# A change to a kernel

A Trainium2 kernel in raw Bass. Each change is traced through the code before it is run; then its result is given, and at the end why.

## The inputs

From the reference program:

~~~python
kernel_name = 'mk_hybrid_d1_jaxref_r4_208a9e'
~~~

The reference program's inputs, by name, type and shape:

~~~text
L0_attn_a_x: float32 [4, 2048, 256]
L0_attn_a_w_qkv: float32 [256, 768]
L0_attn_a_w_proj: float32 [256, 256]
L0_attn_a_b_proj: float32 [256]
L0_attn_b_Wq: float32 [256, 256]
L0_attn_b_Wk: float32 [256, 256]
L0_attn_b_Wv: float32 [256, 256]
L0_attn_b_Wo: float32 [256, 256]
L0_ffn_CB: float32 [256, 256]
L0_ffn_SCB: float32 [256]
L0_ffn_bias: float32 [256]
~~~

## The kernel

This version passes the check below. Parts that the changes do not touch are left out, as marked.

~~~python
from contextlib import ExitStack, contextmanager
import numpy as np
import concourse.bass as bass
from concourse import mybir
F32 = mybir.dt.float32
BF16 = mybir.dt.bfloat16
ALU = mybir.AluOpType
ACT = mybir.ActivationFunctionType
AX = mybir.AxisListType.X
P = 128
B, S, C = 4, 2048, 256
H, D = 16, 16
HG = 4
NG = H // HG
STEPS = B * NG
KC = C // P
QG = 4
GW = S // QG
TG = GW // P
NT = S // P
WIN = 32
WQ = 64
# ... lines 23 to 28 stand in the diff
NEG = -1e30
LOWEST = -3e38
EPS = 1e-5
BUFS = 3
LOOPS = (STEPS - 1) // BUFS
Q_BLOCKS = [(0, 2, 0), (0, 2, 2), (2, 1, 4), (0, 1, 5)]
K_BLOCKS = [(0, 1, 0), (0, 1, 1), (1, 1, 2), (1, 1, 3), (0, 1, 4), (2, 1, 5)]
ROW_LOADS = len(Q_BLOCKS) + len(K_BLOCKS)
# ... lines 37 to 45 stand in the diff
    causal_q[:, GW - P:] = causal_kq.T
    kk = np.arange(P + 2 * WIN)[None, :]
    qq = np.arange(P)[:, None]
    mid = (kk - qq >= 0) & (kk - qq <= 2 * WIN)
    first, last = mid & (kk >= WIN), mid & (kk < P + WIN)
# ... lines 51 to 54 left out
    mid = (k - qq >= 0) & (k - qq <= 2 * WIN)
    first, last = mid & (k >= WIN), mid & (k < P - WIN)
# ... lines 57 to 60 left out
    idx = np.arange(S, dtype=f)
    scale = (f(1.0) / (np.power(f(10000.0), np.arange(0, D, 2, dtype=f) / f(D)) + np.finfo(f).eps)).astype(f)
# ... lines 63 to 69 stand in the diff
    def __init__(self, nc, ctx, first_sem, tag):
        self.nc, self.ctx, self.first_sem, self.tag, self.sems = nc, ctx, first_sem, tag, []
    def sb(self, name, shape, dt=F32):
        return self.ctx.enter_context(self.nc.sbuf_tensor(f"{self.tag}_{name}", shape, dt))
    def ps(self, name, shape):
        return self.ctx.enter_context(self.nc.psum_tensor(f"{self.tag}_{name}", shape, F32))
    def sem(self, name):
        s = self.ctx.enter_context(self.nc.semaphore(f"{self.tag}_{name}", num=self.first_sem + len(self.sems)))
        self.sems.append(s)
        return s
# ... lines 80 to 84 left out
def setup_phase(nc, dram, con, w):
    with ExitStack() as ctx:
# ... lines 87 to 90 left out
        turned = [m.ps(f"turned{k}", [P, 512]) for k in range(KC)]
        with nc.Block() as block:
# ... lines 93 to 112 left out
                dve.tensor_copy(w["ident_b"][:], w["ident"][:]).then_inc(done, 1)
                for k in range(KC):
                    dve.wait_ge(cb_turned, k + 1)
                    dve.tensor_copy(w["ffn"][:, k, :], turned[k][:, 0:C]).then_inc(done, 1)
            @block.tensor
            def _(pe):
                pe.wait_ge(loaded, 16 * 11)
                pe.wait_ge(cb_scaled, KC)
                for k in range(KC):
                    for n in range(KC):
                        last = pe.transpose(turned[k][:, n * P:(n + 1) * P], cb[:, n, k * P:(k + 1) * P], w["ident"][:])
# ... lines 124 to 130 stand in the diff
        X = m.sb("X", [P, NT, C])
        stats = m.sb("stats", [P, TG, 6])
# ... lines 133 to 136 left out
        xn = m.sb("xn", [P, 2, TG, C])
        t_bank = [m.ps(f"t_bank{k}", [P, GW]) for k in range(KC)]
        y_bank = [m.ps(f"y_bank{k}", [P, 2, C]) for k in range(2)]
        x_in = [m.sem(f"x_in{g}") for g in range(QG)]
        x_out = m.sem("x_out")
        consts_in, power_set = m.sem("consts_in"), m.sem("power_set")
        stats_done, mv_done, var_done, rstd_done = (m.sem(n) for n in ("stats_done", "mv_done", "var_done", "rstd_done"))
# ... lines 144 to 164 stand in the diff
                pos_sb = m.sb("pos", [P, S])
            if windows:
                v_pairs = [[(WQ * u, u) for u in (2 * p, 2 * p + 1)] for p in range(NW // 2)]
                ready = lambda g: [p for p in range(NW // 2) if min(QG - 1, (WQ * (2 * p + 1) + P - PAD - 1) // GW) == g]
# ... lines 169 to 190 left out
        def slots():
            for t in range(QG + len(stages) - 1):
                for n in reversed(range(len(stages))):
                    if 0 <= t - n < QG:
# ... lines 195 to 201 stand in the diff
                n += per.get(s, 0)
                if (s, gg) == (stage, g):
                    return n
        def biased_by(stage, g):
# ... lines 206 to 211 stand in the diff
                with nc.Block() as block:
                    yield b, block
                m.barrier_and_clear()
        with batches() as (b, block):
            @block.sync
            def _(sp):
                x_src, x_dst = src(b), dst(b) if dst else None
# ... lines 219 to 226 stand in the diff
                    if stage in ("project", "ffn"):
                        n_y += 2
                    if dst and stage == last_add:
                        sp.wait_ge(y_added, n_y)
                        sp.dma_start(x_dst[:, g * TG:(g + 1) * TG, :], X[:, g * TG:(g + 1) * TG, :]).then_inc(x_out, 16)
                        n_out += 1
                    if stage == "qkv":
                        for which in range(2):
                            for oc in range(2):
                                sp.wait_ge(low_done, n_qk + 1)
                                sp.wait_ge(mid_done, n_qk + 1)
                                sp.wait_ge(hi_done, n_qk + 1)
# ... lines 239 to 245 stand in the diff
                            for i, (_, u) in enumerate(v_pairs[p]):
                                sp.dma_start(scr["v"][b, :, :, u, :].rearrange("h p c -> p h c"),
                                             v_rows[:, n_v % 2, i].rearrange("p (g j) c -> p g (j c)", g=NG)
                                             ).then_inc(v_out[n_v % 2], 16)
                            n_v += 1
# ... lines 251 to 258 stand in the diff
                n_norm = n_y = n_qk = 0
                for stage, g in slots():
                    tiles = range(g * TG, (g + 1) * TG)
# ... lines 262 to 272 left out
                    if stage in norms:
# ... lines 274 to 277 left out
                        if n_norm:
                            dve.wait_ge(rstd_done, n_norm)
                        for i, t in enumerate(tiles):
                            dve.bn_stats(stats[:, i, :], X[:, t, :]).then_inc(stats_done, 1)
                        dve.wait_ge(stats_done, TG * (n_norm + 1))
                        for i in range(TG):
                            dve.bn_aggr(mv[:, i, :], stats[:, i, :]).then_inc(mv_done, 1)
# ... lines 285 to 319 stand in the diff
            def _(pool):
                n_norm = 0
# ... lines 322 to 328 left out
                for stage, g in slots():
                    if stage in norms:
# ... lines 331 to 337 left out
                        if stage == "norm_f":
                            pool.wait_ge(xn_done, TG * n_norm)
                            for t in range(g * TG, (g + 1) * TG):
                                last = pool.tensor_tensor(X[:, t, :], X[:, t, :], w["b_ffn"][:], ALU.add)
                            last.then_inc(biased, 1)
                    if stage == "qkv":
# ... lines 344 to 362 stand in the diff
                            else:
                                out = xT_q[:, k, PAD + g * GW:PAD + (g + 1) * GW]
                            act.activation(out, t_bank[k][:], ACT.Copy).then_inc(turned_out, 1)
                            n_turn += 1
# ... lines 367 to 378 stand in the diff
                            if n_v >= 2:
                                act.wait_ge(v_out[n_v % 2], 32 * (n_v // 2))
                            act.activation(v_rows[:, n_v % 2, :, :, 0:D],
                                           v_bank[n_v % 2][:].rearrange("p u (h d) -> p u h d", h=H),
                                           ACT.Copy).then_inc(v_copied, 1)
                            n_v += 1
# ... lines 385 to 394 stand in the diff
                            values(p)
            @block.tensor
            def _(pe):
                n_norm = n_turn = n_y = n_qk = n_v = 0
                def rows_product(n, lhs, weights):
                    for i in range(2):
                        for k in range(KC):
                            last = pe.matmul(y_bank[n % 2][:, i, :], lhs(i, k), weights[:, k, :],
                                             start=(k == 0), stop=(k == KC - 1))
# ... lines 404 to 415 stand in the diff
                        for i in range(2):
                            if n_y >= 2:
                                pe.wait_ge(y_added, n_y - 1)
# ... lines 419 to 435 stand in the diff
                            nonlocal n_v
                            if n_v >= 2:
                                pe.wait_ge(v_copied, n_v - 1)
# ... lines 439 to 445 left out
                        for i in range(4):
                            if n_qk >= 2:
                                pe.wait_ge(f_done, n_qk - 1)
                            for k in range(KC):
                                last = pe.matmul(qk_bank[n_qk % 2][:], w[w_qkv][:, k, i * P:(i + 1) * P],
                                                 xT_q[:, k, PAD + g * GW:PAD + (g + 1) * GW],
# ... lines 452 to 458 stand in the diff
def attention_phase(nc, con, w, scr, tag, windows, score_scale):
    KW = P + 2 * WIN
# ... lines 461 to 465 left out
    U = len(units)
    last_unit = {g: max(u for u in range(U) if units[u][0] == g) for g in range(QG)}
# ... lines 468 to 475 left out
    jobs_at = [[i for i in range(len(jobs)) if unit_of[i] == u] for u in range(U)]
    group_jobs = [sum(1 for x in jobs if x[0] <= g) for g in range(QG)]
    max_end = [unit_of[group_jobs[g] - 1] for g in range(QG)]
    with ExitStack() as ctx:
        m = Memory(nc, ctx, w["first_sem"], tag)
        QA = m.sb("QA", [P, BUFS, HG, SP_], BF16)
        KA = m.sb("KA", [P, BUFS, HG, SP_], BF16)
        VT = NW if windows else NT
# ... lines 484 to 497 stand in the diff
            mask_q = m.sb("mask_q", [P, 3, 2 * KW], BF16)
        else:
            mask_f = m.sb("mask_f", [P, P])
            mask_k = m.sb("mask_k", [P, P], BF16)
            mask_q = m.sb("mask_q", [P, GW])
            junk = m.sb("junk", [P, 2, GW], BF16)
        s_bank = m.ps("s_bank", [P, 2, 2, GW])
        m_bank = [m.ps(f"m_bank{i}", [P, GW]) for i in range(2)]
        o_bank = m.ps("o_bank", [P, GW])
        x_bank = m.ps("x_bank", [P, GW])
        setup, set_in = m.sem("setup"), m.sem("set_in")
        qk_in = [m.sem(f"qk_in{k}") for k in range(BUFS)]
        v_in = [m.sem(f"v_in{k}") for k in range(BUFS)]
        low_kept = m.sem("low_kept")
        low_in = [[m.sem(f"low_in{k}{g}") for g in range(QG)] for k in range(BUFS)]
        out_done = [m.sem(f"out_done{i}") for i in range(2)]
        s_done, exp_done, pv_done = m.sem("s_done"), m.sem("exp_done"), m.sem("pv_done")
# ... lines 515 to 521 stand in the diff
                    src = scr["qk"][which].rearrange("o h p d s -> (o h) (p d) s")
                    src = src[bass.ds(step * HG, HG), first * D:(first + n) * D, :]
                    sp.dma_start(dst[row * D:(row + n) * D, buf, :, PAD:PAD + S],
                                 src.rearrange("j r s -> r j s")).then_inc(arrived, 16)
        def load_v(sp, step, buf, arrived):
            src = scr["v"].rearrange("b g p u c -> (b g) p u c")[bass.ds(step, 1)]
            sp.dma_start(V[:, buf].rearrange("p u j c -> p (u j c)"),
                         src.rearrange("o p u c -> (o p) (u c)")).then_inc(arrived, 16)
# ... lines 530 to 554 stand in the diff
                dve.memset(o_bank[:], 0.0).then_inc(setup, 1)
                dve.wait_ge(setup, 4)
            @block.gpsimd
            def _(pool):
                for X in (QA, KA):
                    pool.memset(X[:, :, :, 0:PAD], 0.0).then_inc(low_done, 1)
# ... lines 561 to 565 left out
        def part_of_program(steps, loads, block, exp=True, first_max=0):
            K = len(steps)
# ... lines 568 to 586 left out
            def _(sp):
                n_low = n_out = 0
                for k in range(K):
# ... lines 590 to 595 left out
                    for u in range(U + 2):
                        for g in range(QG):
                            if has_max[k] and max_end[g] + 1 == u:
# ... lines 599 to 603 left out
                                sp.dma_start(QA[ROWS:ROWS + PARTS, max_buf[k], :, PAD + g * GW:PAD + (g + 1) * GW],
                                             kept).then_inc(low_in[k][g], 16)
# ... lines 606 to 616 stand in the diff
                        sp.wait_ge(qk_in[k], 16 * ROW_LOADS)
                        sp.wait_ge(v_in[k], 16)
                    if has_max[k]:
                        for g in range(QG):
# ... lines 621 to 660 stand in the diff
                    buf = exp_buf[k]
                    pe.wait_ge(exp_done, 2 * n_pv + 2)
# ... lines 663 to 679 left out
                def maxima(k, i):
                    nonlocal n_job
                    g, j, t, c, n = jobs[i]
                    buf = max_buf[k]
                    if n_job >= 2:
                        pe.wait_ge(m_free, n_job - 1)
                    bank = m_bank[n_job % 2]
                    q_tile = lambda t: QA[0:ROWS, buf, j, PAD + t * P:PAD + (t + 1) * P]
                    if windows:
                        v = 0 if t == 0 else 2 if t == QT - 2 else 1
                        pe.matmul(bank[:, 0:n], w["ident_b"][:], mask_q[:, v, :], start=True, stop=False)
                        for x in range(2):
                            last = pe.matmul(bank[:, x * KW:(x + 1) * KW], q_tile(t + x),
                                             KA[0:ROWS, buf, j, (t + x) * P:(t + x) * P + KW], start=False, stop=(x == 1))
                    else:
                        last = pe.matmul(bank[:, 0:n], q_tile(t), KA[0:ROWS, buf, j, PAD + c * GW:PAD + c * GW + n],
                                         start=True, stop=True)
                    last.then_inc(m_done, 1)
                    n_job += 1
# ... lines 699 to 724 stand in the diff
                                pe.transpose(x_bank[0:HG * TG, 0:P], top[:, g].rearrange("p j t -> p (j t)"),
                                             w["ident"][:]).then_inc(top_turned, 1)
            @block.scalar
            def _(act):
                n_half = n_pv = 0
                for k in range(K):
                    for u in range(U + 2):
                        if exp and u < U:
                            off = units[u][3]
                            for half in range(2):
# ... lines 735 to 737 left out
                                act.activation(probs[:, n_pv % 2, 2 * half:2 * half + 2, off:GW],
                                               s_bank[:, n_half % 2, :, off:GW], ACT.Exp,
                                               scale=score_scale).then_inc(exp_done, 1)
                                n_half += 1
                            n_pv += 1
                        for g in range(QG):
                            if exp and last_unit[g] + 1 == u:
# ... lines 745 to 752 stand in the diff
                                act.wait_ge(top_turned, n + 1)
                                if n >= 1:
                                    act.wait_ge(split_2, n)
                                act.activation(low[:], x_bank[0:HG * TG, 0:P], ACT.Copy, scale=-1.0).then_inc(low_done, 1)
            @block.vector
            def _(dve):
                n_job = 0
                for k in range(K):
                    for u in range(U + 3):
                        if has_max[k] and u < U:
                            for i in jobs_at[u]:
# ... lines 764 to 778 left out
                                if group_jobs[g] == i + 1:
                                    dve.wait_ge(m_free, n_job)
                                    if k:
                                        dve.wait_ge(top_turned, (k - 1) * QG + g + 1)
                                    dve.tensor_reduce(top[:, g], part[:, :, g * TG:(g + 1) * TG, :], AX,
                                                      ALU.max).then_inc(top_done, 1)
# ... lines 785 to 794 stand in the diff
                    for u in range(U + 2):
                        for g in range(QG):
                            n = k * QG + g
                            if has_max[k] and max_end[g] + 1 == u:
                                half = low_parts[:, n % 2]
                                pool.wait_ge(low_done, n + 1)
                                if n >= 2:
                                    pool.wait_ge(low_kept, 16 * (n - 1))
                                pool.tensor_copy(half[:, 0, :], low[:]).then_inc(split_1, 1)
                                pool.wait_ge(split_1, n + 1)
                                pool.tensor_tensor(rest[:], low[:], half[:, 0, :], ALU.subtract).then_inc(split_2, 1)
                                pool.wait_ge(split_2, n + 1)
                                pool.tensor_copy(half[:, 1, :], rest[:]).then_inc(split_3, 1)
# ... lines 808 to 820 stand in the diff
                for n in range(2):
# ... lines 822 to 839 left out
def program(nc, dram, con, out):
    with ExitStack() as ctx:
        def sb(name, shape, dt=F32):
            return ctx.enter_context(nc.sbuf_tensor(name, shape, dt))
        with nc.semaphore("lowest_free") as lowest:
            first_sem = lowest.num
        w = {"first_sem": first_sem, "qkv_a": sb("qkv_a", [P, KC, 3 * C]), "qkv_b": sb("qkv_b", [P, KC, 3 * C]),
             "proj_a": sb("proj_a", [P, KC, C]), "proj_b": sb("proj_b", [P, KC, C]), "ffn": sb("ffn", [P, KC, C]),
             "b_proj": sb("b_proj", [P, C]), "b_ffn": sb("b_ffn", [P, C]),
             "ident": sb("ident", [P, P]), "ident_b": sb("ident_b", [P, P], BF16)}
        x2 = nc.dram_tensor("x2", (B, S, C), F32, kind="Internal").ap()
        qk = [nc.dram_tensor(n, (B * 2, H // 2, PARTS, D, S), BF16, kind="Internal").ap() for n in ("q_parts", "k_parts")]
# ... lines 852 to 862 stand in the diff
        attention_phase(nc, con, w, {"qk": qk, "v": v_w, "attn": attn, "low": low}, "window", True, D ** -0.5)
# ... lines 864 to 870 left out
def kernel(**inputs):
# ... lines 872 to 876 left out
    arrays, dram, con = {}, {}, {}
    for short, name in _INS.items():
        a = _np.ascontiguousarray(inputs[name])
        arrays[f"in_{short}"] = a
        dram[short] = nc.dram_tensor(f"in_{short}", a.shape, _mybir.dt.from_np(a.dtype), kind="ExternalInput").ap()
    for name, a in constants().items():
        arrays[f"const_{name}"] = a
        con[name] = nc.dram_tensor(f"const_{name}", a.shape, _mybir.dt.from_np(a.dtype), kind="ExternalInput").ap()
# ... lines 885 to 888 left out
~~~

## The check

Each version is built for the chip and then run in the instruction-level simulator with its race detector on. The run must end, and the outputs must be finite and agree with the reference within bounds. A version can fail by a data race, a semaphore race, a deadlock, NaN or inf, wrong values, a read of memory that it has not written, or a refusal by the build. The simulator fills memory that was never written with NaN and refuses most reads of bytes that still belong to an earlier tile.

## Change 1, to the kernel above

~~~diff
--- before.py
+++ after.py
@@ -23,6 +23,7 @@
 NW = S // WQ
 PAD = WIN
 SP_ = S + 2 * PAD
+RING = 4
 PARTS = 3
 ROWS = 6 * D
 VW = D + 1
@@ -37,9 +38,6 @@
 def constants():
     f = np.float32
     ident = np.eye(P, dtype=f)
-    spread = np.zeros((P, P), f)
-    for j in range(HG):
-        spread[32 * j + D, 32 * j:32 * j + 32] = 1.0
     k, q = np.arange(P)[:, None], np.arange(P)[None, :]
     causal_kq = np.where(k > q, NEG, 0.0).astype(f)
     causal_q = np.zeros((P, GW), f)
@@ -63,7 +61,7 @@
     ang = (idx[:, None] * scale[None, :]).astype(f)
     pos = np.stack([np.sin(ang), np.cos(ang)], -1).reshape(S, D).astype(f)
     pos_t = np.ascontiguousarray(np.tile(pos.T, (P // D, 1)))
-    return {"ident": ident, "spread": spread, "causal_kq": causal_kq, "causal_q": causal_q,
+    return {"ident": ident, "causal_kq": causal_kq, "causal_q": causal_q,
             "win_q": np.ascontiguousarray(win_q.reshape(P, -1)), "win_k": np.ascontiguousarray(win_k.reshape(P, -1)),
             "pos_t": pos_t}
 class Memory:
@@ -124,7 +122,7 @@
                     last.then_inc(cb_turned, 1)
         m.barrier_and_clear()
 def token_phase(nc, dram, con, w, scr, tag, src, dst, attn_in, w_proj, b_proj, has_ffn, w_qkv, pos, windows):
-    stages = (["project"] if w_proj is not None else []) + (["norm_f", "ffn"] if has_ffn else []) + (
+    stages = (["turn_a", "project"] if w_proj is not None else []) + (["norm_f", "ffn"] if has_ffn else []) + (
         ["norm_q", "qkv"] if w_qkv is not None else [])
     with ExitStack() as ctx:
         m = Memory(nc, ctx, w["first_sem"], tag)
@@ -144,21 +142,22 @@
         xn_done, turned, turned_out = m.sem("xn_done"), m.sem("turned"), m.sem("turned_out")
         y_done, y_added, biased = m.sem("y_done"), m.sem("y_added"), m.sem("biased")
         if w_proj is not None:
-            at = m.sb("at", [P, KC, S])
+            at = m.sb("at", [P, NG, NT, HG * D])
+            xT_a = m.sb("xT_a", [P, KC, GW])
             at_in = [m.sem(f"at_in{g}") for g in range(QG)]
         if has_ffn:
             xT_f = m.sb("xT_f", [P, KC, GW])
         if w_qkv is not None:
             xT_q = m.sb("xT_q", [P, KC, SP_])
-            F = m.sb("F", [P, 2, GW])
-            R = m.sb("R", [P, 2, GW])
-            parts = m.sb("parts", [P, 2, PARTS, GW], BF16)
+            F = m.sb("F", [P, RING, GW])
+            R = m.sb("R", [P, RING, GW])
+            parts = m.sb("parts", [P, RING, PARTS, GW], BF16)
             v_rows = m.sb("v_rows", [P, 2, 2, H, VW])
             qk_bank = [m.ps(f"qk_bank{k}", [P, GW]) for k in range(2)]
             v_bank = [m.ps(f"v_bank{k}", [P, 2, C]) for k in range(2)]
             qk_done, f_done, hi_done, rest_done, mid_done, low_done = (
                 m.sem(n) for n in ("qk_done", "f_done", "hi_done", "rest_done", "mid_done", "low_done"))
-            parts_out = [m.sem(f"parts_out{i}") for i in range(2)]
+            parts_out = [m.sem(f"parts_out{i}") for i in range(RING)]
             v_done, v_copied = m.sem("v_done"), m.sem("v_copied")
             v_out = [m.sem(f"v_out{i}") for i in range(2)]
             if pos:
@@ -195,7 +194,7 @@
                         yield stages[n], t - n
         norms = [s for s in stages if s.startswith("norm")]
         Y = {"project": 2, "ffn": 2}
-        TURN = {"norm_f": KC, "norm_q": KC}
+        TURN = {"turn_a": KC, "norm_f": KC, "norm_q": KC}
         def upto(per, stage, g):
             n = 0
             for s, gg in slots():
@@ -206,6 +205,7 @@
             if stage == "project":
                 return g + 1
             return (QG if b_proj is not None else 0) + upto({"norm_f": 1}, "norm_f", g)
+        norm_turned = [upto(TURN, stage, g) for stage, g in slots() if stage in norms]
         @contextmanager
         def batches():
             with nc.Fori(0, B) as b:
@@ -219,8 +219,9 @@
                 for g in range(QG):
                     sp.dma_start(X[:, g * TG:(g + 1) * TG, :], x_src[:, g * TG:(g + 1) * TG, :]).then_inc(x_in[g], 16)
                     if w_proj is not None:
-                        sp.dma_start(at[:, :, g * GW:(g + 1) * GW],
-                                     attn_in(b)[:, :, g * GW:(g + 1) * GW]).then_inc(at_in[g], 16)
+                        sp.dma_start(at[:, :, g * TG:(g + 1) * TG, :].rearrange("p h t c -> p h (t c)"),
+                                     attn_in(b)[:, :, g * TG:(g + 1) * TG, :].rearrange("p h t c -> p h (t c)")
+                                     ).then_inc(at_in[g], 16)
                 n_qk = n_v = n_y = n_out = 0
                 last_add = "ffn" if has_ffn else "project"
                 for stage, g in slots():
@@ -239,7 +240,7 @@
                                 for part in range(PARTS):
                                     sp.dma_start(
                                         scr["qk"][which][b * 2 + oc, :, part, :, g * GW:(g + 1) * GW],
-                                        parts[:, n_qk % 2, part, :]).then_inc(parts_out[n_qk % 2], 16)
+                                        parts[:, n_qk % RING, part, :]).then_inc(parts_out[n_qk % RING], 16)
                                 n_qk += 1
                         for p in ready(g):
                             sp.wait_ge(v_copied, n_v + 1)
@@ -251,8 +252,9 @@
                 if n_out:
                     sp.wait_ge(x_out, 16 * n_out)
                 if n_qk:
+                    for i in range(RING):
+                        sp.wait_ge(parts_out[i], 16 * PARTS * (n_qk // RING))
                     for i in range(2):
-                        sp.wait_ge(parts_out[i], 16 * PARTS * (n_qk // 2))
                         sp.wait_ge(v_out[i], 32 * (n_v // 2))
             @block.vector
             def _(dve):
@@ -285,35 +287,36 @@
                         dve.wait_ge(rstd_done, n_norm + 1)
                         dve.wait_ge(mv_done, TG * (n_norm + 1))
                         if n_norm >= 2:
-                            dve.wait_ge(turned, KC * (n_norm - 1))
+                            dve.wait_ge(turned, norm_turned[n_norm - 2])
                         for i, t in enumerate(tiles):
                             dve.tensor_scalar(xn[:, n_norm % 2, i, :], X[:, t, :], mv[:, i, 0:1], rstd[:, i:i + 1],
                                               ALU.subtract, ALU.mult).then_inc(xn_done, 1)
                         n_norm += 1
                         dve.wait_ge(xn_done, TG * n_norm)
                     if stage == "qkv":
-                        def full(n, i):
+                        def full(n):
                             dve.wait_ge(qk_done, n + 1)
-                            if n >= 2:
-                                dve.wait_ge(hi_done, n - 1)
-                                dve.wait_ge(rest_done, n - 1)
+                            if n >= RING:
+                                dve.wait_ge(hi_done, n - RING + 1)
+                                dve.wait_ge(rest_done, n - RING + 1)
                             if pos:
-                                dve.tensor_tensor(F[:, n % 2, :], qk_bank[n % 2][:], pos_sb[:, g * GW:(g + 1) * GW],
+                                dve.tensor_tensor(F[:, n % RING, :], qk_bank[n % 2][:], pos_sb[:, g * GW:(g + 1) * GW],
                                                   ALU.add).then_inc(f_done, 1)
                             else:
-                                dve.tensor_copy(F[:, n % 2, :], qk_bank[n % 2][:]).then_inc(f_done, 1)
+                                dve.tensor_copy(F[:, n % RING, :], qk_bank[n % 2][:]).then_inc(f_done, 1)
                         def rest(n):
                             dve.wait_ge(f_done, n + 1)
                             dve.wait_ge(hi_done, n + 1)
-                            if n >= 2:
-                                dve.wait_ge(mid_done, n - 1)
-                                dve.wait_ge(low_done, n - 1)
-                            dve.tensor_tensor(R[:, n % 2, :], F[:, n % 2, :], parts[:, n % 2, 0, :],
+                            if n >= RING:
+                                dve.wait_ge(mid_done, n - RING + 1)
+                                dve.wait_ge(low_done, n - RING + 1)
+                            dve.tensor_tensor(R[:, n % RING, :], F[:, n % RING, :], parts[:, n % RING, 0, :],
                                               ALU.subtract).then_inc(rest_done, 1)
                         for i in range(4):
-                            full(n_qk + i, i)
-                            if i >= 1:
-                                rest(n_qk + i - 1)
+                            full(n_qk + i)
+                            if i >= 2:
+                                rest(n_qk + i - 2)
+                        rest(n_qk + 2)
                         rest(n_qk + 3)
                         n_qk += 4
             @block.gpsimd
@@ -344,19 +347,23 @@
                         for i in range(4):
                             pool.wait_ge(rest_done, n_qk + 1)
                             pool.wait_ge(mid_done, n_qk + 1)
-                            if n_qk >= 2:
-                                pool.wait_ge(parts_out[n_qk % 2], 16 * PARTS * (n_qk // 2))
-                            pool.tensor_tensor(parts[:, n_qk % 2, 2, :], R[:, n_qk % 2, :], parts[:, n_qk % 2, 1, :],
+                            if n_qk >= RING:
+                                pool.wait_ge(parts_out[n_qk % RING], 16 * PARTS * (n_qk // RING))
+                            pool.tensor_tensor(parts[:, n_qk % RING, 2, :], R[:, n_qk % RING, :], parts[:, n_qk % RING, 1, :],
                                                ALU.subtract).then_inc(low_done, 1)
                             n_qk += 1
             @block.scalar
             def _(act):
                 n_turn = n_qk = n_v = 0
                 for stage, g in slots():
-                    if stage in norms:
+                    if stage in TURN:
                         for k in range(KC):
                             act.wait_ge(turned, n_turn + 1)
-                            if stage == "norm_f":
+                            if stage == "turn_a":
+                                if g >= 1:
+                                    act.wait_ge(y_done, upto(Y, "project", g - 1))
+                                out = xT_a[:, k, :]
+                            elif stage == "norm_f":
                                 if g >= 1:
                                     act.wait_ge(y_done, upto(Y, "ffn", g - 1))
                                 out = xT_f[:, k, :]
@@ -367,12 +374,12 @@
                     if stage == "qkv":
                         def hi(n):
                             act.wait_ge(f_done, n + 1)
-                            if n >= 2:
-                                act.wait_ge(parts_out[n % 2], 16 * PARTS * (n // 2))
-                            act.activation(parts[:, n % 2, 0, :], F[:, n % 2, :], ACT.Copy).then_inc(hi_done, 1)
+                            if n >= RING:
+                                act.wait_ge(parts_out[n % RING], 16 * PARTS * (n // RING))
+                            act.activation(parts[:, n % RING, 0, :], F[:, n % RING, :], ACT.Copy).then_inc(hi_done, 1)
                         def mid(n):
                             act.wait_ge(rest_done, n + 1)
-                            act.activation(parts[:, n % 2, 1, :], R[:, n % 2, :], ACT.Copy).then_inc(mid_done, 1)
+                            act.activation(parts[:, n % RING, 1, :], R[:, n % RING, :], ACT.Copy).then_inc(mid_done, 1)
                         def values(p):
                             nonlocal n_v
                             act.wait_ge(v_done, n_v + 1)
@@ -385,10 +392,11 @@
                         todo = list(ready(g))
                         for i in range(4):
                             hi(n_qk + i)
-                            if i >= 1:
-                                mid(n_qk + i - 1)
-                            elif todo:
+                            if i >= 2:
+                                mid(n_qk + i - 2)
+                            if todo:
                                 values(todo.pop(0))
+                        mid(n_qk + 2)
                         mid(n_qk + 3)
                         n_qk += 4
                         for p in todo:
@@ -404,12 +412,12 @@
                     last.then_inc(y_done, 1)
                 for stage, g in slots():
                     if stage == "project":
-                        pe.wait_ge(at_in[g], 16)
+                        pe.wait_ge(turned_out, upto(TURN, "turn_a", g))
                         for i in range(2):
                             if n_y >= 2:
                                 pe.wait_ge(y_added, n_y - 1)
-                            c0 = g * GW + 2 * i * P
-                            rows_product(n_y, lambda t, k: at[:, k, c0 + t * P:c0 + (t + 1) * P], w[w_proj])
+                            c0 = 2 * i * P
+                            rows_product(n_y, lambda t, k: xT_a[:, k, c0 + t * P:c0 + (t + 1) * P], w[w_proj])
                             n_y += 1
                     if stage == "ffn":
                         pe.wait_ge(turned_out, upto(TURN, "norm_f", g))
@@ -419,17 +427,23 @@
                             c0 = 2 * i * P
                             rows_product(n_y, lambda t, k: xT_f[:, k, c0 + t * P:c0 + (t + 1) * P], w["ffn"])
                             n_y += 1
-                    if stage in norms:
-                        pe.wait_ge(xn_done, TG * (n_norm + 1))
+                    if stage in TURN:
+                        if stage == "turn_a":
+                            pe.wait_ge(at_in[g], 16)
+                        else:
+                            pe.wait_ge(xn_done, TG * (n_norm + 1))
                         for k in range(KC):
-                            if n_norm:
+                            if n_turn >= KC:
                                 pe.wait_ge(turned_out, n_turn - KC + 1)
                             for i in range(TG):
-                                last = pe.transpose(t_bank[k][:, i * P:(i + 1) * P],
-                                                    xn[:, n_norm % 2, i, k * P:(k + 1) * P], w["ident"][:])
+                                if stage == "turn_a":
+                                    rows = at[:, k * NG // KC:(k + 1) * NG // KC, g * TG + i, :]
+                                else:
+                                    rows = xn[:, n_norm % 2, i, k * P:(k + 1) * P]
+                                last = pe.transpose(t_bank[k][:, i * P:(i + 1) * P], rows, w["ident"][:])
                             last.then_inc(turned, 1)
                             n_turn += 1
-                        n_norm += 1
+                        n_norm += stage != "turn_a"
                     if stage == "qkv":
                         pe.wait_ge(turned_out, upto(TURN, "norm_q", g))
                         def values(p):
@@ -452,7 +466,7 @@
                                                  start=(k == 0), stop=(k == KC - 1))
                             last.then_inc(qk_done, 1)
                             n_qk += 1
-                            if i == 0 and todo:
+                            if todo:
                                 values(todo.pop(0))
                         for p in todo:
                             values(p)
@@ -484,14 +498,13 @@
         V = m.sb("V", [P, BUFS, VT, HG, VW])
         probs = m.sb("probs", [P, 2, HG, GW])
         o_sb = m.sb("o_sb", [P, 2, GW])
-        inv = m.sb("inv", [P, GW])
-        o_norm = m.sb("o_norm", [P, 2, GW])
+        inv = m.sb("inv", [P, TG, HG])
+        o_norm = m.sb("o_norm", [P, 2, TG, HG, D])
         part = m.sb("part", [P, HG, QT, QG])
         top = m.sb("top", [P, QG, HG, TG])
         low = m.sb("low", [HG * TG, P])
         rest = m.sb("rest", [HG * TG, P])
         low_parts = m.sb("low_parts", [HG * TG, 2, PARTS, P], BF16)
-        spread = m.sb("spread", [P, P])
         if windows:
             mask_f = m.sb("mask_f", [P, 3 * GW])
             mask_k = m.sb("mask_k", [P, 3, GW], BF16)
@@ -515,7 +528,7 @@
         m_done, m_free, part_done, top_done = m.sem("m_done"), m.sem("m_free"), m.sem("part_done"), m.sem("top_done")
         top_turned, low_done, split_1, split_2, split_3, split_4 = (
             m.sem(n) for n in ("top_turned", "low_done", "split_1", "split_2", "split_3", "split_4"))
-        o_copied, sum_spread, inv_done, norm_done = (m.sem(n) for n in ("o_copied", "sum_spread", "inv_done", "norm_done"))
+        o_copied, o_turned, inv_done, norm_done = (m.sem(n) for n in ("o_copied", "o_turned", "inv_done", "norm_done"))
         def load(sp, step, buf, arrived):
             for blocks, dst, which in ((Q_BLOCKS, QA, 0), (K_BLOCKS, KA, 1)):
                 for first, n, row in blocks:
@@ -530,25 +543,24 @@
         with nc.Block() as block:
             @block.sync
             def _(sp):
-                sp.dma_start(spread[:], con["spread"]).then_inc(set_in, 16)
                 if windows:
                     sp.dma_start(mask_f[:, 0:3 * GW], con["win_k"]).then_inc(set_in, 16)
                     sp.wait_ge(setup, 1)
                     sp.dma_start(mask_f[:, 0:6 * KW], con["win_q"]).then_inc(set_in, 16)
-                    sp.wait_ge(set_in, 48)
+                    sp.wait_ge(set_in, 32)
                 else:
                     sp.dma_start(mask_f[:], con["causal_kq"]).then_inc(set_in, 16)
                     sp.dma_start(mask_q[:], con["causal_q"]).then_inc(set_in, 16)
-                    sp.wait_ge(set_in, 48)
+                    sp.wait_ge(set_in, 32)
             @block.vector
             def _(dve):
                 if windows:
+                    dve.wait_ge(set_in, 16)
+                    dve.tensor_copy(mask_k[:].rearrange("p a n -> p (a n)"), mask_f[:]).then_inc(setup, 1)
                     dve.wait_ge(set_in, 32)
-                    dve.tensor_copy(mask_k[:].rearrange("p a n -> p (a n)"), mask_f[:]).then_inc(setup, 1)
-                    dve.wait_ge(set_in, 48)
                     dve.tensor_copy(mask_q[:].rearrange("p a n -> p (a n)"), mask_f[:, 0:6 * KW]).then_inc(setup, 1)
                 else:
-                    dve.wait_ge(set_in, 48)
+                    dve.wait_ge(set_in, 32)
                     dve.tensor_copy(mask_k[:], mask_f[:]).then_inc(setup, 1)
                     dve.memset(junk[:], 0.0).then_inc(setup, 1)
                 dve.memset(part[:], LOWEST).then_inc(setup, 1)
@@ -606,11 +618,10 @@
                                 n_low += 1
                             if exp and last_unit[g] + 2 == u:
                                 sp.wait_ge(norm_done, n_out + 1)
-                                for j in range(HG):
-                                    dst = scr["attn"].rearrange("b (g j d) s -> (b g) j d s", g=NG, j=HG)
-                                    dst = dst[bass.ds(steps[k], 1), j, :, g * GW:(g + 1) * GW]
-                                    sp.dma_start(dst.rearrange("o d s -> (o d) s"),
-                                                 o_norm[32 * j:32 * j + D, n_out % 2, :]).then_inc(out_done[n_out % 2], 16)
+                                dst = scr["attn"][bass.ds(steps[k], 1), :, g * TG:(g + 1) * TG, :]
+                                sp.dma_start(dst.rearrange("o p t c -> (o p) (t c)"),
+                                             o_norm[:, n_out % 2].rearrange("p t j d -> p (t j d)")
+                                             ).then_inc(out_done[n_out % 2], 16)
                                 n_out += 1
                 for k in range(K):
                     if loads[k] is not None:
@@ -621,40 +632,39 @@
                             sp.wait_ge(low_in[k][g], 16)
                 if exp:
                     for i in range(2):
-                        sp.wait_ge(out_done[i], 16 * HG * (n_out // 2))
+                        sp.wait_ge(out_done[i], 16 * (n_out // 2))
             @block.tensor
             def _(pe):
                 n_job = n_half = n_pv = 0
-                def scores(k, u):
+                def scores(k, u, half):
                     nonlocal n_half
                     g, kb, _, off = units[u]
                     buf = exp_buf[k]
-                    if k and u == last_unit.get(g - 1, -1) + 1:
+                    if half == 0 and k and u == last_unit.get(g - 1, -1) + 1:
                         pe.wait_ge(low_in[k - 1][g], 16)
-                    for half in range(2):
-                        if n_half >= 2:
-                            pe.wait_ge(exp_done, n_half - 1)
-                        for i in range(2):
-                            j = 2 * half + i
-                            bank = s_bank[:, n_half % 2, i, :]
-                            if windows:
-                                v = 0 if g == 0 else 2 if g == QG - 1 else 1
-                                pe.matmul(bank, w["ident_b"][:], mask_k[:, v, :], start=True, stop=False)
-                                for n in range(GW // WQ):
-                                    q0 = g * GW + n * WQ
-                                    last = pe.matmul(bank[:, n * WQ:(n + 1) * WQ], KA[0:ROWS + PARTS, buf, j, q0:q0 + P],
-                                                     QA[0:ROWS + PARTS, buf, j, PAD + q0:PAD + q0 + WQ],
-                                                     start=False, stop=(n == GW // WQ - 1))
-                            else:
-                                diag = kb >= TG * g
-                                last = pe.matmul(bank[:, off:GW], KA[0:ROWS + PARTS, buf, j, PAD + kb * P:PAD + (kb + 1) * P],
-                                                 QA[0:ROWS + PARTS, buf, j, PAD + g * GW + off:PAD + (g + 1) * GW],
-                                                 start=True, stop=not diag)
-                                if diag:
-                                    last = pe.matmul(bank[:, off:off + P], w["ident_b"][:], mask_k[:],
-                                                     start=False, stop=True)
-                        last.then_inc(s_done, 1)
-                        n_half += 1
+                    if n_half >= 2:
+                        pe.wait_ge(exp_done, n_half - 1)
+                    for i in range(2):
+                        j = 2 * half + i
+                        bank = s_bank[:, n_half % 2, i, :]
+                        if windows:
+                            v = 0 if g == 0 else 2 if g == QG - 1 else 1
+                            pe.matmul(bank, w["ident_b"][:], mask_k[:, v, :], start=True, stop=False)
+                            for n in range(GW // WQ):
+                                q0 = g * GW + n * WQ
+                                last = pe.matmul(bank[:, n * WQ:(n + 1) * WQ], KA[0:ROWS + PARTS, buf, j, q0:q0 + P],
+                                                 QA[0:ROWS + PARTS, buf, j, PAD + q0:PAD + q0 + WQ],
+                                                 start=False, stop=(n == GW // WQ - 1))
+                        else:
+                            diag = kb >= TG * g
+                            last = pe.matmul(bank[:, off:GW], KA[0:ROWS + PARTS, buf, j, PAD + kb * P:PAD + (kb + 1) * P],
+                                             QA[0:ROWS + PARTS, buf, j, PAD + g * GW + off:PAD + (g + 1) * GW],
+                                             start=True, stop=not diag)
+                            if diag:
+                                last = pe.matmul(bank[:, off:off + P], w["ident_b"][:], mask_k[:],
+                                                 start=False, stop=True)
+                    last.then_inc(s_done, 1)
+                    n_half += 1
                 def values(k, u):
                     nonlocal n_pv
                     g, kb, _, off = units[u]
@@ -699,26 +709,35 @@
                 def take_x_bank(k, u, kind, g):
                     sums, tops, before = uses_before(k, u, kind, g)
                     if before == "sum":
-                        pe.wait_ge(inv_done, sums)
+                        pe.wait_ge(norm_done, sums)
                     if before == "top":
                         pe.wait_ge(low_done, tops)
                 for k in range(K):
                     if has_max[k] and exp and k:
                         pe.wait_ge(qk_in[k - 1], 16 * ROW_LOADS)
                     for u in range(U + 2):
+                        todo = jobs_at[u] if has_max[k] and u < U else []
+                        quarter = len(todo) // 4
                         if exp and u < U:
-                            scores(k, u)
-                        if has_max[k] and u < U:
-                            for i in jobs_at[u]:
-                                maxima(k, i)
+                            scores(k, u, 0)
+                        for i in todo[:quarter]:
+                            maxima(k, i)
+                        if exp and u < U:
+                            scores(k, u, 1)
+                        for i in todo[quarter:2 * quarter]:
+                            maxima(k, i)
                         if exp and 1 <= u <= U:
                             values(k, u - 1)
+                        for i in todo[2 * quarter:]:
+                            maxima(k, i)
                         for g in range(QG):
                             if exp and last_unit[g] + 2 == u:
                                 take_x_bank(k, u, "sum", g)
                                 pe.wait_ge(o_copied, k * QG + g + 1)
-                                pe.matmul(x_bank[:], spread[:], o_sb[:, (k * QG + g) % 2, :], start=True,
-                                          stop=True).then_inc(sum_spread, 1)
+                                for t in range(TG):
+                                    last = pe.transpose(x_bank[:, t * P:(t + 1) * P],
+                                                        o_sb[:, (k * QG + g) % 2, t * P:(t + 1) * P], w["ident"][:])
+                                last.then_inc(o_turned, 1)
                             if has_max[k] and max_end[g] + 1 == u:
                                 take_x_bank(k, u, "top", g)
                                 pe.wait_ge(top_done, k * QG + g + 1)
@@ -745,8 +764,7 @@
                                 n = k * QG + g
                                 act.wait_ge(pv_done, k * U + last_unit[g] + 1)
                                 if n >= 2:
-                                    act.wait_ge(sum_spread, n - 1)
-                                    act.wait_ge(norm_done, n - 1)
+                                    act.wait_ge(o_turned, n - 1)
                                 act.activation(o_sb[:, n % 2, :], o_bank[:], ACT.Copy).then_inc(o_copied, 1)
                             if has_max[k] and max_end[g] + 1 == u:
                                 n = k * QG + g
@@ -785,10 +803,15 @@
                         for g in range(QG):
                             if exp and last_unit[g] + 2 == u:
                                 n = k * QG + g
-                                dve.wait_ge(sum_spread, n + 1)
-                                if n >= 1:
-                                    dve.wait_ge(norm_done, n)
-                                dve.reciprocal(inv[:], x_bank[:]).then_inc(inv_done, 1)
+                                rows = x_bank[:].rearrange("p (t j r) -> p t j r", t=TG, j=HG)
+                                dve.wait_ge(o_turned, n + 1)
+                                dve.reciprocal(inv[:], rows[:, :, :, D]).then_inc(inv_done, 1)
+                                dve.wait_ge(inv_done, n + 1)
+                                if n >= 2:
+                                    dve.wait_ge(out_done[n % 2], 16 * (n // 2))
+                                dve.tensor_tensor(o_norm[:, n % 2], rows[:, :, :, 0:D],
+                                                  inv[:].unsqueeze(3).broadcast_to([P, TG, HG, D]),
+                                                  ALU.mult).then_inc(norm_done, 1)
             @block.gpsimd
             def _(pool):
                 for k in range(K):
@@ -808,13 +831,6 @@
                                 pool.wait_ge(split_3, n + 1)
                                 pool.tensor_tensor(half[:, 2, :], rest[:], half[:, 1, :],
                                                    ALU.subtract).then_inc(split_4, 1)
-                            if exp and last_unit[g] + 2 == u:
-                                pool.wait_ge(inv_done, n + 1)
-                                pool.wait_ge(o_copied, n + 1)
-                                if n >= 2:
-                                    pool.wait_ge(out_done[n % 2], 16 * HG * (n // 2))
-                                pool.tensor_tensor(o_norm[:, n % 2, :], o_sb[:, n % 2, :], inv[:],
-                                                   ALU.mult).then_inc(norm_done, 1)
         with nc.Block() as block:
             @block.sync
             def _(sp):
@@ -852,11 +868,11 @@
         v_w = nc.dram_tensor("v_w", (B, NG, P, NW, HG * VW), F32, kind="Internal").ap()
         v_t = nc.dram_tensor("v_t", (B, NG, P, NT, HG * VW), F32, kind="Internal").ap()
         low = nc.dram_tensor("low_maxima", (BUFS * QG, PARTS, HG, GW), BF16, kind="Internal").ap()
-        attn = nc.dram_tensor("attn", (B, C, S), F32, kind="Internal").ap()
+        attn = nc.dram_tensor("attn", (STEPS, P, NT, HG * D), F32, kind="Internal").ap()
         def rows(x):
             return lambda b: x[bass.ds(b, 1)].rearrange("o (t p) c -> p (o t) c", p=P)
         def attn_in(b):
-            return attn[bass.ds(b, 1)].rearrange("o (k p) s -> p (o k) s", p=P)
+            return attn[bass.ds(b * NG, NG)].rearrange("h p t c -> p h t c")
         setup_phase(nc, dram, con, w)
         token_phase(nc, dram, con, w, {"qk": qk, "v": v_w}, "first", rows(dram["x"]), None, None, None, None, False,
                     "qkv_a", False, True)
~~~

### Trace

1. Inventory, in diff order.
- `RING = 4` is added, and the `spread` constant is removed.
- Stage `turn_a` goes before `project`.
- `at` becomes [P, NG, NT, 64] and `xT_a` is new. `F`, `R`, `parts` and `parts_out` go from 2 to 4 slots.
- `TURN` gains `turn_a`, and `norm_turned` is new.
- The SP load of `at`, the part stores and the final waits change.
- DVE `full`/`rest` use RING, and `rest` lags by 2. Pool's low part uses RING.
- ACT evacuates `turn_a`. `hi`/`mid` use RING, `mid` lags by 2, and `values` is called at every `i`.
- PE: `project` reads `xT_a`, `turn_a` transposes use `t_bank`, and `values` is called after every qk product.
- Attention: `inv` and `o_norm` are reshaped, `spread` goes, and `o_turned` replaces `sum_spread`. `set_in` counts drop by 16.
- The store of `o_norm` is one DMA. Scores are split by half, with maxima interleaved. x_bank gets four transposes. The normalising multiply moves from Pool to DVE.
- DRAM `attn` becomes (STEPS, P, NT, 64).

2. Space. Token phase growth per partition: `xT_a` 4096 B, `F` and `R` 4096 B each, `parts` 6144 B, about 18 KiB. The large printed tiles (X 16384, at 16384, xn 8192, xT_q 16896, xT_f 4096, pos 8192, rings 28672, v_rows 4352, xT_a 4096, weights about 21 KiB) come to roughly 126 KiB, under the 208 KiB usable on trn2. PSUM stays at 2+2+2+2 = 8 banks.

3. `turn_a`. Does `xT_a`, a single buffer, get overwritten too early? ACT waits `y_done >= upto(Y, "project", g - 1)`. `slots()` walks stages in reverse, so PE issues project(g-1) before turn_a(g). `t_bank[k]`: at n_turn = 2 PE waits `turned_out >= 1`, the evacuation of bank 0's first use; at n_turn = 3 it waits for 2. `norm_turned[n_norm - 2]` counts all turns up to that norm, so `xn` reuse is covered. Channels: k selects head groups 2k and 2k+1, 2*64 = 128 columns, which matches channel order. The operand is a [128, 2, 64] pattern with partitions in dim 0; the Trainium skill allows element steps in later dims.

4. Rings in DVE. Does `full(4)` overwrite F slot 0 early? It waits `hi_done >= 1` and `rest_done >= 1`, both readers of F[0]. `rest(4)` waits `mid_done >= 1` and `low_done >= 1`, the readers of R[0]. `hi(4)` waits `parts_out[0] >= 48`, exactly three DMAs. The final n_qk = 16 gives 48*4 = 192 per slot, which equals four uses of three DMAs.

5. ACT order in the `qkv` stage needs a hand run, since `elif todo` became `if todo` with one `values` per `i`. How many pairs does `ready(0)` hold? The test is (64*(2p+1) + 95)//512. p=0: 159, p=1: 287, p=2: 415, all give 0. p=3: 543 gives 1. So `ready(0)` = [0, 1, 2], three pairs. The first token phase is called with windows = True and has the qkv stage.

6. ACT, batch 0, g = 0, from n_qk = 0, n_v = 0:
- i=0: hi(0), then values(0), n_v becomes 1.
- i=1: hi(1), then values(1), n_v becomes 2.
- i=2: hi(2), mid(0), then values(2) with n_v = 2. Its line `if n_v >= 2: act.wait_ge(v_out[n_v % 2], 32 * (n_v // 2))` waits for `v_out[0] >= 32`.
- Only after that come hi(3), mid(1), mid(2), mid(3).

7. Who increments `v_out[0]`? Up to the 32 that values(2) waits for, only the SP stores of pair 0, two DMAs of 16 each. On SP they stand under `for p in ready(g):`, at the indentation of `for which in range(2)`, so after both qk loops. Before reaching them SP must pass four rounds of `low_done`, `mid_done` and `hi_done` at n_qk + 1 = 1, 2, 3, 4.

8. How far does SP get?
- Round 1: hi(0) done; DVE's rest(0) follows full(2), which needs qk_done 3; mid(0) done; Pool gives low_done = 1. SP stores part set 0.
- Round 2 needs `mid_done >= 2`. mid(1) stands on ACT after values(2) and hi(3). ACT is stopped in values(2).
- SP therefore never issues a `v_out` store, and ACT never reaches mid(1). The cycle is ACT values(2) -> v_out[0] -> SP round 2 -> mid_done 2 -> ACT mid(1).

9. Could something release it? `v_rows` still has two slots, and `v_out` starts at zero after the previous clear. ScalarE's queue is strict FIFO per the Trainium skill's TensorE page, so mid(1) cannot pass the blocked activation. Larger `parts` rings do not help, because the wait is on `v_out`. In the old order only values(0) came inside the loop; hi(0..3) and mid(0..3) preceded values(1) and values(2), so SP could finish its four rounds and reach pair 0's stores. The move of the third call ahead of hi(3) is what closes the cycle.

10. PE in the same group: qk0, v0, qk1, v1, qk2, v2 (v_copied >= 1, met), qk3 (f_done >= 2, met). PE is not in the cycle. DVE stops at `rest(3)`, which needs hi_done 4.

11. Attention, briefly. x_bank reuse: PE now waits `norm_done`, after DVE's last read. `inv` reuse: o_turned n+1 follows PE's norm_done wait, made directly or before an intervening top use. `o_sb` slot n%2 is freed by `o_turned >= n-1`. `o_norm` waits out_done[n%2] at 16*(n//2), one DMA per use. x_bank columns are t*128 + 32j + r, so the sum is at r = D. The DVE multiply has one PSUM tensor input and one SBUF input. `set_in` is 16 then 32 with windows and 32 without; `setup` still reaches 4. Nothing wrong stands out.

12. Weighing. The cycle of steps 6 to 8 is met in the first token phase, batch 0, group 0, and depends on no timing. The attention changes are reached only later. The forecast is a deadlock, with ACT waiting for `v_out[0]` and SP waiting for `mid_done` 2.

Verdict before the run: it deadlocks (chance of passing: 3 in 100).

### Result

The version was refused by the build.

~~~text
AssertionError: matmul: the stationary operand (lhsT) lowers to [[4096, 128], [1024, 2], [1, 64]], which must be a [K, M] pattern with exactly one free dimension (got 3 dims including the partition dim); slice or rearrange lhsT so its free dims merge (the compiler back end: "RHS AP can only have one free dimension")
  line 902, in kernel: program(nc, dram, con, out)
  line 880, in program: token_phase(nc, dram, con, w, {"qk": qk, "v": v_t}, "middle", rows(dram["x"]), rows(x2), attn_in, "proj_a", "b_proj",
  line 404, in token_phase: @block.tensor
  line 443, in _: last = pe.transpose(t_bank[k][:, i * P:(i + 1) * P], rows, w["ident"][:])
~~~

## Trying a fix

The message refuses the `turn_a` transpose: its stationary operand may have one free dimension. `at` is [P, NG, NT, HG * D], so a partition holds 4 * 16 * 64 = 4096 elements and head groups lie 16 * 64 = 1024 apart; two groups of 64 give `[[4096, 128], [1024, 2], [1, 64]]`. Step 3 saw this pattern and wrongly allowed it. The repair puts a token tile's 256 channels side by side. Storing `at` as [P, NT, C] does so at the load, one DMA per head group, four increments of 16, and keeps one 128-column transpose per tile. The other printed transposes take contiguous columns. The refusal also hid the deadlock of steps 6 to 8, so in this patch `values` on ScalarE stays within two early calls per group, the slots of `v_rows`.

~~~diff
--- before.py
+++ after.py
@@ -143,5 +143,5 @@
         y_done, y_added, biased = m.sem("y_done"), m.sem("y_added"), m.sem("biased")
         if w_proj is not None:
-            at = m.sb("at", [P, NG, NT, HG * D])
+            at = m.sb("at", [P, NT, C])
             xT_a = m.sb("xT_a", [P, KC, GW])
             at_in = [m.sem(f"at_in{g}") for g in range(QG)]
@@ -220,7 +220,7 @@
                     sp.dma_start(X[:, g * TG:(g + 1) * TG, :], x_src[:, g * TG:(g + 1) * TG, :]).then_inc(x_in[g], 16)
                     if w_proj is not None:
-                        sp.dma_start(at[:, :, g * TG:(g + 1) * TG, :].rearrange("p h t c -> p h (t c)"),
-                                     attn_in(b)[:, :, g * TG:(g + 1) * TG, :].rearrange("p h t c -> p h (t c)")
-                                     ).then_inc(at_in[g], 16)
+                        for h in range(NG):
+                            sp.dma_start(at[:, g * TG:(g + 1) * TG, h * HG * D:(h + 1) * HG * D],
+                                         attn_in(b)[:, h, g * TG:(g + 1) * TG, :]).then_inc(at_in[g], 16)
                 n_qk = n_v = n_y = n_out = 0
                 last_add = "ffn" if has_ffn else "project"
@@ -395,5 +395,5 @@
                             if i >= 2:
                                 mid(n_qk + i - 2)
-                            if todo:
+                            if i < 2 and todo:
                                 values(todo.pop(0))
                         mid(n_qk + 2)
@@ -430,5 +430,5 @@
                     if stage in TURN:
                         if stage == "turn_a":
-                            pe.wait_ge(at_in[g], 16)
+                            pe.wait_ge(at_in[g], 16 * NG)
                         else:
                             pe.wait_ge(xn_done, TG * (n_norm + 1))
@@ -438,5 +438,5 @@
                             for i in range(TG):
                                 if stage == "turn_a":
-                                    rows = at[:, k * NG // KC:(k + 1) * NG // KC, g * TG + i, :]
+                                    rows = at[:, g * TG + i, k * P:(k + 1) * P]
                                 else:
                                     rows = xn[:, n_norm % 2, i, k * P:(k + 1) * P]
~~~

The operand becomes 128 contiguous columns, and channel order h, j, d is kept. Four loads per group give 64, which PE waits for in full; `at` keeps its 16384 bytes. With two early `values` calls, ScalarE waits only for stores of an earlier group before hi(3) and the last mids, so SP can finish its four rounds; PE's third product needs only the first copy. The remaining risk is the strided DMA and code not yet built or run, notably the causal attention. Chance of passing: 82 in 100.

The patched version passed the check.

The run confirms that the patched version builds and meets the check's bounds in the simulator; it was not run on a chip. The patch cures the refusal by laying a token tile's 256 channels side by side. It gives up one load per group for four, and ScalarE's third and fourth early `values` calls. No run tested `if i < 2 and todo:` alone, so the hidden deadlock rests on the recount.

## Why change 1 failed

The rule that decides is the build's own: the stationary operand of a matmul or transpose without a DoubleRow `perf_mode` must lower to exactly one free dimension after the partition dim. Before the change `at` kept channels on partitions, and `project` read a run of P columns at one `k`, so the pattern had a single free dim.

The second fault, recounted but not run, has its own rule: an engine may wait for a buffer's store only if the storing engine can reach that store without later work of the waiting engine. The old order made one `values` call before hi(3), within the two slots.

On a chip. The build refuses this version, so no program exists and nothing reaches a chip.

The trace in hindsight. Step 3 failed. It wrote down the exact operand, "a [128, 2, 64] pattern with partitions in dim 0", and closed it with the general rule on partitions, never asking what the stationary operand allows. The Trainium skill's TensorE page gives the transpose as `out = in.T @ identity` and a matmul as `lhsT.T @ rhs`, so `rows` is lhsT. The other printed lhsT slices have, or merge into, a single free dim; this one was new.

The deadlock of steps 5 to 8 recounts correctly. Step 12 is inexact about where SP stands: SP's first wait in the second round is `sp.wait_ge(low_done, n_qk + 1)`, so it stops on `low_done` 2, which Pool gives only after `mid_done` 2. The cycle is the same. It was not run, since building the "middle" phase failed first. The ranking in step 12 left out that a refusal by the build precedes any simulated wait. The patched version breaks the cycle by holding ScalarE's third `values` call of a group back until after the last mid.

To carry over. When a change feeds a new slice to `pe.transpose` or to a matmul's lhsT, write its [step, count] list and check that everything after the partition dim merges into one free dim. Look for such refusals in every phase before ranking a hang that only a run could reach, and mend both faults when both are found.
